# A change to a kernel

A Trainium2 kernel in raw Bass. Each change is traced through the code before it is run; then its result is given, and at the end why.

## The inputs

From the reference program:

~~~python
kernel_name = 'mk_flamingo_gated_d1_seqx_r4_d19e44'
~~~

The reference program's inputs, by name, type and shape:

~~~text
x: float32 [4, 512, 256]
ctx_768: float32 [4, 1024, 192]
g_xattn: float32 [1]
g_ffn: float32 [1]
L0_xattn_Wq: float32 [256, 256]
L0_xattn_bq: float32 [256]
L0_xattn_Wk: float32 [192, 256]
L0_xattn_bk: float32 [256]
L0_xattn_Wv: float32 [192, 256]
L0_xattn_bv: float32 [256]
L0_xattn_Wo: float32 [256, 256]
L0_xattn_bo: float32 [256]
L0_ffn_norm_weight: float32 [256]
L0_ffn_router_w: float32 [8, 256]
L0_ffn_sw1: float32 [256, 1024]
L0_ffn_sb1: float32 [1024]
L0_ffn_sw2: float32 [1024, 256]
L0_ffn_sb2: float32 [256]
L0_ffn_ew1: float32 [8, 256, 1024]
L0_ffn_eb1: float32 [8, 1024]
L0_ffn_ew2: float32 [8, 1024, 256]
L0_ffn_eb2: float32 [8, 256]
~~~

## The kernel

This version passes the check below. Parts that the changes do not touch are left out, as marked.

~~~python
from contextlib import ExitStack
import concourse.bass as bass
from concourse import mybir
ALU = mybir.AluOpType
ACT = mybir.ActivationFunctionType
AX = mybir.AxisListType
F32 = mybir.dt.float32
F32R = mybir.dt.float32r
BF16 = mybir.dt.bfloat16
I32 = mybir.dt.int32
U32 = mybir.dt.uint32
P = 128
LN_EPS, RMS_EPS, TOP_EPS = 1e-5, 1e-8, 1e-6
Z_LOW, Z_HIGH = -88.7, 16.635533
CLAMP = 10000.0
LOGIT_SAFE, V_SAFE = 40.0, 1e24
COMBINE_E = [13, 13, 14, 14, 15, 15]
AHEAD = 6
def flamingo_block(nc, x, ctx_kv, g_xattn, g_ffn, wq, bq, wk, bk, wv, bv, wo, bo,
                   norm_w, router_w, sw1, sb1, sw2, sb2, ew1, eb1, ew2, eb2, out):
    B, NQ, D = x.shape
    _, NK, CK = ctx_kv.shape
    E, _, H = ew1.shape
    HEADS, DH = 16, 16
    PH = P // DH
    SCALE = float(DH) ** -0.5
    QT = NQ // P
    T = B * QT
    KT = NK // P
    KD = D // P
    CH = CK // 2
    HM = H // P
    GROUPS = HEADS // 4
    CHUNK = 2 * P
    SHARED = B * NQ // CHUNK
    SLOTS = (2 * B * NQ - E) // CHUNK + E
    CAP = B * NQ + CHUNK
    S, R = "shared", "routed"
    CHUNKS = [(S, c) for c in range(AHEAD)] + [(R, j) for j in range(SLOTS)] + [(S, c) for c in range(AHEAD, SHARED)]
    SETS = SLOTS + 2
    def set_of(i):
        kind, c = CHUNKS[i]
        return c + 1 if kind == R else 0 if c < AHEAD else SETS - 1
    def last_of(s):
        return max(i for i in range(len(CHUNKS)) if set_of(i) == s)
    PASSES = ((0, 0), (0, 1), (1, 0))
    ROWS = 64 + len(PASSES) * DH
    DEEP = 4
    x_t = x.rearrange("b (t p) d -> b p t d", p=P)
    ctx_t = ctx_kv.rearrange("b (t p) c -> b p t c", p=P)
    out_t = out.rearrange("b (t p) d -> (b t) p d", p=P)
    k_rows = nc.dram_tensor("k_rows", (B, 2, D, NK), F32).ap()
    q_rows = nc.dram_tensor("q_rows", (B, 2, D, NQ), F32).ap()
    slot_x = nc.dram_tensor("slot_x", (E * CAP, D + 1), F32).ap()
    y_tok = nc.dram_tensor("y_tok", (2 * B * NQ + CHUNK, D), F32).ap()
    maxima = nc.dram_tensor("maxima", (B, HEADS // 2, P, 2 * NQ), F32).ap()
    b1_cols = nc.dram_tensor("b1_cols", (E + 1, P, HM), F32).ap()
    with ExitStack() as top:
        def sem(name):
            return top.enter_context(nc.semaphore(name))
        def sb(name, shape, dt=F32, scope=top):
            return scope.enter_context(nc.sbuf_tensor(name, shape, dt))
        x_sb = sb("x_sb", [P, T, D])
        normed = sb("normed", [P, T, D + 1])
        wo_p = [sb(f"wo_p{i}", [P, KD, D], F32R) for i in range(2)]
        ident = sb("ident", [P, P])
        before = sb("before", [P, P])
        ones = sb("ones", [P, P])
        bo_bc = sb("bo_bc", [P, D])
        tanh_g = sb("tanh_g", [P, 2])
        g_bc = sb("g_bc", [P, 2])
        rw_t = sb("rw_t", [P, KD, E])
        iota_e = sb("iota_e", [P, E])
        iota_s = sb("iota_s", [P, SLOTS])
        stat6 = sb("stat6", [P, QT, 6])
        mv = sb("mv", [P, 2, QT, 2])
        rs = sb("rs", [P, 4, QT])
        ra = sb("ra", [P, QT])
        rt = sb("rt", [P, QT])
        ms = sb("ms", [P, QT])
        half_neg = sb("half_neg", [P, QT])
        z_all = sb("z_all", [P, T, 2])
        e_all = sb("e_all", [P, 2, T])
        r_all = sb("r_all", [P, 2, T])
        dest = sb("dest", [P, 2, T], U32)
        flag = sb("flag", [1, 1], I32)
        one = ExitStack()
        k_stack = sb("k_stack", [P, HEADS // 2, NK], F32R, one)
        q_stack = sb("q_stack", [P, HEADS // 2, 2, NQ], F32R, one)
        v_sb = [sb(f"v{n}", [P, KT, HEADS, DH + 1], F32, one) for n in range(B)]
        qkv = ExitStack()
        ctx_raw = sb("ctx_raw", [P, KT, CK], F32, qkv)
        ctx_p = [sb(f"ctx_p{i}", [CH, 2, NK], F32R, qkv) for i in range(2)]
        xn_p = [sb(f"xn_p{i}", [P, KD, NQ], F32R, qkv) for i in range(2)]
        wq_p = [sb(f"wq_p{i}", [P, KD, D], F32R, qkv) for i in range(2)]
        wk_p = [sb(f"wk_p{i}", [CH, 2, D], F32R, qkv) for i in range(2)]
        wv_p = [sb(f"wv_p{i}", [CH, 2, D], F32R, qkv) for i in range(2)]
        bv_bc = sb("bv_bc", [P, 2, D], F32, qkv)
        qk_col = sb("qk_col", [P, 2 * KD], F32, qkv)
        bq_col, bk_col = qk_col[:, 0:KD], qk_col[:, KD:2 * KD]
        head_of = sb("head_of", [P, HEADS + PH], F32R, qkv)
        junk = sb("junk", [P, 512], BF16, qkv)
        v_ss = sb("v_ss", [P, B, KT // 2], F32, qkv)
        norm2 = sb("norm2", [HEADS, B, 3], I32, qkv)
        k_max = sb("k_max", [HEADS, B], F32, qkv)
        qk_max = sb("qk_max", [HEADS, B], F32, qkv)
        checks = sb("checks", [P, 2], F32, qkv)
        v_ok = sb("v_ok", [P, B, KT // 2], F32, qkv)
        raw = ExitStack()
        w_raw = sb("w_raw", [P, 4, 512], F32, raw)
        bias_rows = sb("bias_rows", [P, P], F32, raw)
        b1_all = sb("b1_all", [P, E + 1, HM], F32, raw)
        rw_rows = sb("rw_rows", [E, D], F32, raw)
        head_f = sb("head_f", [P, HEADS + PH], F32, raw)
        raw.close()
        stage_s = [sb(f"stage_s{i}", [P, 512], F32R, qkv) for i in range(DEEP)]
        stage_p = [[sb(f"stage_p{i}{j}", [P, 512], F32R, qkv) for j in range(2)] for i in range(DEEP)]
        qkv.close()
        prob = [[sb(f"prob{k}{i}", [P, 2, NQ], F32, one) for i in range(2)] for k in range(2)]
        clip = [sb(f"clip{i}", [P, 2, NQ], F32, one) for i in range(2)]
        high = [sb(f"high{i}", [P, 2, NQ], F32, one) for i in range(2)]
        is_num = sb("is_num", [P, 2, NQ], F32, one)
        keep = sb("keep", [P, 2], F32, one)
        after_at = ExitStack()
        o_t = sb("o_t", [P, GROUPS, NQ], F32, after_at)
        on = [sb(f"on{i}", [P, HEADS, DH], F32, after_at) for i in range(2)]
        on_p = [[sb(f"on_p{i}{j}", [P, KD, P], F32R, after_at) for j in range(2)] for i in range(2)]
        r_sum = sb("r_sum", [P, HEADS], F32, after_at)
        n_t = sb("n_t", [P, QT, KD, P], F32, after_at)
        nw_bc = sb("nw_bc", [P, D], F32, after_at)
        second = sb("second", [P, QT, D + 1], F32, after_at)
        logits = sb("logits", [P, QT, E], F32, after_at)
        z_c = sb("z_c", [P, QT, E], F32, after_at)
        z_top = sb("z_top", [P, QT, 8], F32, after_at)
        e_top = sb("e_top", [P, QT, 8], U32, after_at)
        mask = [sb(f"mask{i}", [P, QT, E], F32, after_at) for i in range(2)]
        mask_s = sb("mask_s", [P, QT, E], F32, after_at)
        upto = sb("upto", [P, QT + 1, E], F32, after_at)
        pos = sb("pos", [P, QT, E], F32, after_at)
        pick = sb("pick", [P, QT, E], F32, after_at)
        dest_f = sb("dest_f", [P, 2, QT], F32, after_at)
        n_i = sb("n_i", [P, E], I32, after_at)
        n_s = sb("n_s", [P, E], I32, after_at)
        n_slots = sb("n_slots", [P, E], F32, after_at)
        scan = sb("scan", [P, E], F32, after_at)
        scan_2 = sb("scan_2", [P, E], F32, after_at)
        reached = sb("reached", [P, SLOTS, E - 1], F32, after_at)
        pad_f = sb("pad_f", [P, E], F32, after_at)
        last_slot = sb("last_slot", [P, 1], F32, after_at)
        slot_n = sb("slot_n", [P, SLOTS], F32, after_at)
        slot_ef = sb("slot_ef", [P, SLOTS], F32, after_at)
        slot_1st = sb("slot_1st", [P, SLOTS], F32, after_at)
        after_at.close()
        one.close()
        two = ExitStack()
        raw_0 = [sb(f"w{i}_raw0", [P, 2048], F32, two) for i in (1, 2)]
        h_p0 = [sb(f"h_p0{j}", [P, HM, CHUNK], F32R, two) for j in range(2)]
        w1_p0 = [sb(f"w1_p0{j}", [P, KD, H], F32R, two) for j in range(2)]
        h_p1 = [sb(f"h_p1{j}", [P, HM, CHUNK], F32R, two) for j in range(2)]
        w2_p0 = [sb(f"w2_p0{j}", [P, HM, D], F32R, two) for j in range(2)]
        xt_p = [[sb(f"xt_p{i}{j}", [P, KD, CHUNK], F32R, two) for j in range(2)] for i in range(2)]
        h_f = [sb(f"h_f{i}", [P, 2, CHUNK], F32, two) for i in range(2)]
        y_sb = [sb(f"y_sb{i}", [P, 2, D], F32, two) for i in range(2)]
        h_p = [h_p0, h_p1]
        set_0 = dict(raw=raw_0, w1=w1_p0, w2=w2_p0)
        b1_sb = [sb(f"b1_sb{i}", [P, HM], F32, two) for i in range(3)]
        b2_sb = [sb(f"b2_sb{i}", [P, D], F32, two) for i in range(3)]
        zero_rows = sb("zero_rows", [P, 2, D + 1], F32, two)
        y_row = [sb(f"y_row{i}", [P, 2], U32, two) for i in range(4)]
        first = sb("first", [P, E + 1], F32, two)
        first_row = sb("first_row", [P, E], F32, two)
        pad_row = sb("pad_row", [P, E], I32, two)
        slot_e = sb("slot_e", [P, SLOTS], I32, two)
        slot_row = sb("slot_row", [P, SLOTS], I32, two)
        s_top = sb("s_top", [P, T, 2], F32, two)
        s_sum = sb("s_sum", [P, T], F32, two)
        w_top = sb("w_top", [P, T, 2], F32, two)
        x_in = [sb(f"x_in{i}", [P, 2, D + 1], F32, two) for i in range(2)]
        last_1 = ExitStack()
        y_all = [sb(f"y_all{i}", [P, T, D], F32, last_1) for i in range(2)]
        last_1.close()
        set_1 = dict(raw=[sb(f"w{i}_raw1", [P, 2048], F32, two) for i in (1, 2)],
                     w1=[sb(f"w1_p1{j}", [P, KD, H], F32R, two) for j in range(2)],
                     w2=[sb(f"w2_p1{j}", [P, HM, D], F32R, two) for j in range(2)])
        w1_raw = [w["raw"][0][:, :].rearrange("p (k h) -> p k h", k=KD) for w in (set_0, set_1)]
        w2_raw = [w["raw"][1][:, :].rearrange("p (k d) -> p k d", k=HM) for w in (set_0, set_1)]
        w1_p, w2_p = [[w[name] for w in (set_0, set_1)] for name in ("w1", "w2")]
        two.close()
        sc = [top.enter_context(nc.psum_tensor(f"sc{i}", [P, 2, 512], F32)) for i in range(3)]
        pv = top.enter_context(nc.psum_tensor("pv", [P, 512], F32))
        mb = top.enter_context(nc.psum_tensor("mb", [P, 512], F32))
# ... lines 192 to 225 left out
        slow_keep = sem("slow_keep")
        slow_logits = sem("slow_logits")
        stage_out = [sem(f"stage_out{i}") for i in range(DEEP)]
        stack_in = [sem(f"stack_in{h}") for h in range(2)]
        scores_done = sem("scores_done")
        exp_done = sem("exp_done")
        pv_done = sem("pv_done")
# ... lines 233 to 258 left out
        TX, TC, Q, K, V, N = range(6)
        PREP = []
# ... lines 261 to 272 left out
        FILLS = len(PREP)
        STAGED = [(n, kind, j) for n, kind, j in PREP if kind in (Q, K)]
        STAGES = len(STAGED)
        BY_ACT = (TX, TC, Q, K, V)
        def acts(f):
            return sum(kind in BY_ACT for _, kind, _ in PREP[:f + 1])
        def at(n, kind, j):
            return PREP.index((n, kind, j))
        def outs(i, s):
            return 32 * ((s - i + DEEP - 1) // DEEP)
        def stores(i, before_chunk):
            return sum(kind == R for k, (kind, _) in enumerate(CHUNKS) if k % 2 == i and k < before_chunk)
        def prep_bank(f):
            f %= 8
            return sc[f // 2][:, f % 2, :] if f < 6 else pv[:, :] if f == 6 else mb[:, :]
        def norm_staged(n, which):
            return [STAGED.index((n, Q, m) if which == 2 else (n, K, 2 * which + m)) for m in range(KD)]
        def norm_of(s):
            n, kind, j = STAGED[s]
            return at(n, N, 2 if kind == Q else j // 2)
        T1, T2, T3, T4, T5, T6 = range(6)
        POST = ((T1, 0), (T1, 1), (T2, 0), (T1, 2), (T2, 1), (T3, 0), (T1, 3), (T2, 2),
                (T3, 1), (T2, 3), (T3, 2), (T3, 3), (T4, 0), (T4, 1), (T5, 0), (T5, 1), (T6, 0))
        EARLY = 12
        WS = GROUPS * KT
        POST_AT = list(range(EARLY)) + [18, 19, 20, 21, 26]
        NORM_AT = 16
        X, EIGHTHS = "x", 8
        LAST_AT = list(range(EARLY)) + [17, 18, 19, 20, 23]
        LAST_NORM, SLOTS_AT = 14, 30
        COMBINE_AT = [EIGHTHS * (AHEAD + SLOTS) + k for k in COMBINE_E]
        W1_LOW_AT = 1
        def turn_at(i):
            return 5 if i == AHEAD - 1 else 3
        MB = [(X, 0)]
        for at_e in range(len(CHUNKS) * EIGHTHS):
            MB += [(B - 1, i) for i, when in enumerate(LAST_AT) if when == at_e]
            if at_e % EIGHTHS == turn_at(at_e // EIGHTHS) and at_e // EIGHTHS + 1 < len(CHUNKS):
                MB += [(X, at_e // EIGHTHS + 1)]
        SPLIT_1, SPLIT_2 = B * WS - 10, B * WS - 8
        FIRST_X = (B - 1) * len(POST) + 1
        def mb_bank(k):
            return mb[:, :] if k <= FIRST_X or (k - FIRST_X) % 2 == 0 else sc[2][:, 1, :]
        def result_bank(i):
            return pv[:, :] if i % 2 == 0 else sc[2][:, 0, :]
        def mb_count(what):
            return (B - 1) * len(POST) + MB.index(what) + 1
        STACK = 4 * len(PASSES) * 16
        def post_slot(b, s):
            return POST_AT.index(s) if b > 0 and s in POST_AT else None
        def after(n, kind, t):
            i = POST.index((kind, t))
            return n * len(POST) + i + 1 if n < B - 1 else mb_count((n, i))
        CHECKS = HEADS * B + P * B * KT // 2
        def hps(f):
            return sc[f % 4 // 2][:, f % 2, :].rearrange("p (r n) -> p r n", r=2)
        block = top.enter_context(nc.Block())
        @block.sync
        def _(sp):
            def load(dst, src, done):
                sp.dma_start(dst, src).then_inc(done, 16)
# ... lines 334 to 341 left out
            def write_rows(s):
                n, kind, j = STAGED[s]
                m, half = (j, 0) if kind == Q else (j % 2, j // 2)
                rows = (q_rows if kind == Q else k_rows)[n]
                for part in range(2):
                    if part == 0:
                        sp.wait_ge(act_read, acts(at(*STAGED[s])))
                    else:
                        sp.wait_ge(dve_read, at(*STAGED[s]) + 1)
                    sp.dma_start(rows[part, m * P:(m + 1) * P, half * 512:half * 512 + 512],
                                 stage_p[s % DEEP][part][:, :].bitcast(F32)).then_inc(stage_out[s % DEEP], 16)
            def stack_loads(n, h, done):
                pairs = slice(4 * h, 4 * h + 4)
                return [(stack[64 * a + DH * blk:64 * a + DH * blk + DH, pairs, :].bitcast(F32),
                         rows[n, part].rearrange("(pair a d) n -> a d pair n", a=2, d=DH)[a, :, pairs, :], done)
                        for blk, parts in enumerate(((0, 0), (0, 1), (1, 0))) for a in range(2)
                        for rows, stack, part in ((k_rows, k_stack, parts[0]), (q_rows, q_stack[:, :, a], parts[1]))]
            def load_stacks(n, h, done):
                for dst, src, done in stack_loads(n, h, done):
                    load(dst, src, done)
            def next_stacks(n, h):
                sp.wait_ge(scores_done, 2 * KT * ((n - 1) * GROUPS + 2 * h + 2))
                load_stacks(n, h, stack_in[h])
            written = max(norm_staged(0, 2)) + 1
# ... lines 366 to 382 left out
            with sp.If(held < CHECKS):
                pair = 0
                for n in range(B):
                    for g in range(GROUPS):
                        if n >= 1 and g % 2 == 0:
                            sp.wait_ge(slow_scores, 2 * KT * ((n - 1) * GROUPS + g + 2))
                            load_stacks(n, g // 2, slow_stack)
# ... lines 390 to 397 left out
                for n in range(B):
                    for g in range(GROUPS):
                        for i in range(2):
                            if n or g:
                                sp.wait_ge(slow_logits, 2 * KT * (n * GROUPS + g))
                            sp.dma_start(high[i][:, :, :].rearrange("p a n -> p (a n)"),
                                         maxima[n, 2 * g + i]).then_inc(slow_max_in[i], 16)
                        if n + 1 < B and g % 2:
                            next_stacks(n + 1, g // 2)
            with sp.Else():
# ... lines 408 to 410 left out
            def load_w1(s):
                m1 = sw1
                if 0 < s < SETS - 1:
                    e = sp.value_load(slot_e[0:1, s - 1:s], min_val=0, max_val=E - 1)
                    m1 = ew1[bass.ds(e, 1)].rearrange("e d h -> (e d) h")
                if s >= 2:
                    sp.wait_ge(w1_hi, s - 1)
                    sp.wait_ge(w1_lo, s - 1)
                sp.dma_start(w1_raw[s % 2], m1.rearrange("(k p) h -> p k h", p=P)).then_inc(raw1_in[s % 2], 16)
            def load_w2(s):
                m2 = sw2
                if 0 < s < SETS - 1:
                    e = sp.value_load(slot_e[0:1, s - 1:s], min_val=0, max_val=E - 1)
                    m2 = ew2[bass.ds(e, 1)].rearrange("e h d -> (e h) d")
                if s >= 2:
                    sp.wait_ge(w2_hi, s - 1)
                    sp.wait_ge(w2_lo, s - 1)
                sp.dma_start(w2_raw[s % 2], m2.rearrange("(k p) d -> p k d", p=P)).then_inc(raw2_in[s % 2], 16)
            def load_biases(s):
                c1, c2 = b1_cols[0], sb2.rearrange("(a n) -> a n", a=1)
                if 0 < s < SETS - 1:
                    e = sp.value_load(slot_e[0:1, s - 1:s], min_val=0, max_val=E - 1)
                    c1 = b1_cols[1:E + 1][bass.ds(e, 1)].rearrange("e p m -> (e p) m")
                    c2 = eb2[bass.ds(e, 1), :]
                if s >= 3:
                    sp.wait_ge(relu_done, HM // 2 * (last_of(s - 3) + 1))
                    sp.wait_ge(y_read, last_of(s - 3) + 1)
                sp.dma_start(b1_sb[s % 3][:, :], c1).then_inc(biases_in[s % 3], 16)
                sp.dma_start(b2_sb[s % 3][:, :], c2.to_broadcast([P, D])).then_inc(biases_in[s % 3], 16)
            def load_slot(j):
                row = sp.value_load(slot_row[0:1, j:j + 1], min_val=0, max_val=E * CAP - CHUNK)
                if j >= 2:
                    sp.wait_ge(post_read, mb_count((X, CHUNKS.index((R, j - 2)))))
                sp.dma_start(x_in[j % 2][:, :, :],
                             slot_x[bass.ds(row, CHUNK), :].rearrange("(t p) d -> p t d", p=P)
                             ).then_inc(x_in_done[j % 2], 16)
            sp.wait_ge(scores_done, 2 * KT * (B * GROUPS - 2))
            load_w1(0)
            load_w2(0)
# ... lines 450 to 484 left out
        def _(pool):
            count = [0]
            def step(ins):
                count[0] += 1
                ins.then_inc(pool_step, 1)
                pool.wait_ge(pool_step, count[0])
            step(nc.gpsimd.memset(ident[:, :], 0.0))
            step(nc.gpsimd.affine_select(out=ident[:, :], in_=ident[:, :], compare_op=ALU.not_equal,
                                         fill=1.0, base=0, pattern=[[-1, P]], channel_multiplier=1))
            step(nc.gpsimd.memset(head_f[:, :], 1.0))
            step(nc.gpsimd.affine_select(out=head_f[:, :], in_=head_f[:, :], compare_op=ALU.is_ge,
                                         fill=0.0, base=PH * DH, pattern=[[-DH, HEADS + PH]], channel_multiplier=1))
            step(nc.gpsimd.affine_select(out=head_f[:, :], in_=head_f[:, :], compare_op=ALU.is_ge,
                                         fill=0.0, base=DH - 1 - PH * DH, pattern=[[DH, HEADS + PH]],
                                         channel_multiplier=-1))
            step(nc.gpsimd.memset(half_neg[:, :], -0.5))
            nc.gpsimd.tensor_copy(head_of[:, :], head_f[:, :]).then_inc(ident_set, 1)
            pool.wait_ge(ident_set, 1)
            def rsqrt(which, src, eps):
                step(nc.gpsimd.tensor_scalar(ra[:, :], src, eps, None, ALU.add))
                step(nc.gpsimd.tensor_tensor(rs[:, which, :], ra[:, :], half_neg[:, :], ALU.pow))
                step(nc.gpsimd.tensor_tensor(rt[:, :], rs[:, which, :], rs[:, which, :], ALU.mult))
                step(nc.gpsimd.tensor_tensor(rt[:, :], rt[:, :], ra[:, :], ALU.mult))
                step(nc.gpsimd.tensor_scalar(rt[:, :], rt[:, :], -0.5, 1.5, ALU.mult, ALU.add))
                return nc.gpsimd.tensor_tensor(rs[:, which, :], rs[:, which, :], rt[:, :], ALU.mult)
            rounds = [0]
            def wait_stats():
                rounds[0] += 1
                pool.wait_ge(stats_done, rounds[0])
            def norm_x(n):
                wait_stats()
                rsqrt(0, mv[:, 0, :, 1], LN_EPS).then_inc(rstd_done, 1)
                pool.wait_ge(rstd_done, rounds[0])
            def norm_mlp(n):
                wait_stats()
                var = mv[:, 1, :, 1]
                step(rsqrt(1, var, LN_EPS))
                step(nc.gpsimd.tensor_tensor(ms[:, :], rs[:, 1, :], rs[:, 1, :], ALU.mult))
                step(nc.gpsimd.tensor_tensor(ms[:, :], ms[:, :], var, ALU.mult))
                step(rsqrt(2, ms[:, :], RMS_EPS))
                nc.gpsimd.tensor_tensor(rs[:, 3, :], rs[:, 1, :], rs[:, 2, :], ALU.mult).then_inc(rstd_done, 1)
                pool.wait_ge(rstd_done, rounds[0])
            norm_x(0)
            step(nc.gpsimd.memset(q_stack[0:64, :, 1, :].bitcast(F32), 0.0))
            step(nc.gpsimd.memset(q_stack[32:64, :, 0, :].bitcast(F32), 0.0))
            step(nc.gpsimd.memset(k_stack[32:64, :, :].bitcast(F32), 0.0))
            nc.gpsimd.memset(q_stack[64:P, :, 0, :].bitcast(F32), 0.0).then_inc(zeros_set, 1)
            pool.wait_ge(zeros_set, 1)
            step(nc.gpsimd.memset(before[:, :], 1.0))
            step(nc.gpsimd.affine_select(out=before[:, :], in_=before[:, :], compare_op=ALU.is_gt,
                                         fill=0.0, base=0, pattern=[[1, P]], channel_multiplier=-1))
            step(nc.gpsimd.memset(ones[:, :], 1.0))
            step(nc.gpsimd.iota(iota_e[:, :], pattern=[[1, E]], base=0, channel_multiplier=0,
                                allow_small_or_imprecise_dtypes=True))
            step(nc.gpsimd.iota(iota_s[:, :], pattern=[[1, SLOTS]], base=0, channel_multiplier=0,
                                allow_small_or_imprecise_dtypes=True))
            step(nc.gpsimd.iota(normed[:, :, D].bitcast(I32), pattern=[[P, T]], base=0, channel_multiplier=1))
            for v in v_sb:
                step(nc.gpsimd.memset(v[:, :, :, DH:DH + 1], 1.0))
            pool.nop().then_inc(consts_set, 1)
            for n in range(1, B):
                norm_x(n)
            pool.wait_ge(tanh_done, 1)
            step(nc.gpsimd.tensor_scalar(bo_bc[:, :], bo_bc[:, :], tanh_g[:, 0:1], None, ALU.mult))
            for n in range(B):
                pool.wait_ge(xn_done, n + 1)
                at_rows = x_sb[:, n * QT:(n + 1) * QT, :]
                nc.gpsimd.tensor_tensor(at_rows, at_rows, bo_bc[:, :].unsqueeze(1).to_broadcast([P, QT, D]),
                                        ALU.add).then_inc(bo_added, 1)
            pool.wait_ge(flag_done, 1)
            held = pool.value_load(flag[0:1, 0:1], min_val=0, max_val=CHECKS)
            with pool.If(held < CHECKS):
                for pair in range(B * GROUPS * 2):
                    pool.wait_ge(slow_high, pair + 1)
                    both = high[pair % 2][:, :, :].rearrange("p a n -> p (a n)")
                    nc.gpsimd.partition_all_reduce(both, both, P, bass.bass_isa.ReduceOp.max).then_inc(slow_max, 1)
                pool.wait_ge(slow_num, 1)
                nc.gpsimd.partition_all_reduce(keep[:, 1:2], keep[:, 0:1], P,
                                               bass.bass_isa.ReduceOp.max).then_inc(slow_keep, 1)
            with pool.Else():
                pass
            def w2_low(s):
                pool.wait_ge(w2_hi, s + 1)
                if s >= 2:
                    pool.wait_ge(y_done, last_of(s - 2) + 1)
                nc.gpsimd.tensor_tensor(w2_p[s % 2][1][:, :, :], w2_raw[s % 2],
                                        w2_p[s % 2][0][:, :, :].bitcast(F32), ALU.subtract).then_inc(w2_lo, 1)
            def scatter_y(i):
                pool.wait_ge(y_read, i + 1)
                if i > AHEAD:
                    pool.wait_ge(y_out[(i - 1) % 2], 32 * stores((i - 1) % 2, i))
                for t in range(2):
                    pool.indirect_dma_start(out=y_tok, out_offset=bass.IndirectOffsetOnAxis(ap=y_row[i % 4][:, t:t + 1], axis=0),
                                            in_=y_sb[i % 2][:, t, :], in_offset=None).then_inc(y_out[i % 2], 16)
            for n in range(B):
                norm_mlp(n)
                if n == B - 2:
                    w2_low(0)
                pool.wait_ge(dest_done, n + 1)
                for t in range(n * QT, (n + 1) * QT):
                    for c in range(2):
                        pool.indirect_dma_start(out=slot_x, out_offset=bass.IndirectOffsetOnAxis(ap=dest[:, c, t:t + 1], axis=0),
                                                in_=normed[:, t, :] if c == 0 else second[:, t - n * QT, :],
                                                in_offset=None).then_inc(scattered, 16)
            for s in range(1, SETS):
                i = AHEAD + s - 3
                if i >= AHEAD:
                    scatter_y(i)
                w2_low(s)
            scatter_y(AHEAD + SLOTS - 1)
        @block.scalar
        def _(act):
            def row(v):
                return v.rearrange("(a n) -> a n", a=1).to_broadcast([P, v.shape[0]])
            nb = HM * (E + 1)
            for dst, src in ((bias_rows[nb:nb + KD, :], bq.rearrange("(k p) -> k p", p=P)),
                             (bias_rows[nb + KD:nb + 2 * KD, :], bk.rearrange("(k p) -> k p", p=P)),
                             (bias_rows[0:HM, :], sb1.rearrange("(m p) -> m p", p=P)),
                             (bias_rows[HM:nb, :], eb1.rearrange("e (m p) -> (e m) p", p=P)),
                             (rw_rows[:, :], router_w)):
                act.dma_start(dst, src).then_inc(loaded_bias, 16)
            for dst, src in ((bv_bc[:, 0, :], row(bv)), (bv_bc[:, 1, :], row(bv)), (bo_bc[:, :], row(bo)),
                             (g_bc[:, 0:1], row(g_xattn)), (g_bc[:, 1:2], row(g_ffn))):
                act.dma_start(dst, src).then_inc(loaded_small, 16)
            act.wait_ge(b1_read, 2)
            act.dma_start(b1_cols.rearrange("s p m -> p s m"), b1_all[:, :, :]).then_inc(b1_out, 16)
            s = 0
            for f, (n, kind, j) in enumerate(PREP):
                if kind == N:
                    continue
                act.wait_ge(fill_done, f + 1)
                bank = prep_bank(f)
                if kind == TX:
                    last = nc.scalar.activation(xn_p[0][:, j, :], bank, ACT.Copy)
                elif kind == TC:
                    k, half = j % 2, j // 2
                    last = nc.scalar.activation(ctx_p[0][:, k, half * 512:half * 512 + 512],
                                                bank[0:CH, :], ACT.Copy)
                elif kind == V:
                    act.wait_ge(act_read, acts(f) - 1)
                    last = nc.scalar.activation(junk[:, :], bank, ACT.Square, accum_out=v_ss[:, n, j:j + 1])
                else:
                    bias = bq_col[:, j:j + 1] if kind == Q else bk_col[:, j % 2:j % 2 + 1]
                    if s == 0:
                        act.wait_ge(b1_out, 16)
                        act.wait_ge(w_split, 4)
                    if s >= DEEP:
                        act.wait_ge(fill_done, norm_of(s - DEEP) + 1)
                        act.wait_ge(stage_out[s % DEEP], outs(s % DEEP, s))
                    nc.scalar.activation(stage_s[s % DEEP][:, :], bank, ACT.Square, bias=bias)
                    last = nc.scalar.activation(stage_p[s % DEEP][0][:, :], bank, ACT.Identity, bias=bias)
                    s += 1
                last.then_inc(act_read, 1)
                if (kind, j) == (TC, 3) and n + 1 < B:
                    act.dma_start(ctx_raw[:, :, :], ctx_t[n + 1]).then_inc(loaded_ctx, 16)
            act.wait_ge(loaded_small, 16 * 5)
            nc.scalar.activation(tanh_g[:, :], g_bc[:, :], ACT.Tanh).then_inc(tanh_done, 1)
            def w1_high(s):
                act.wait_ge(raw1_in[s % 2], 16 * (s // 2 + 1))
                if s >= 2:
                    act.wait_ge(h_done, HM // 2 * (last_of(s - 2) + 1))
                nc.scalar.activation(w1_p[s % 2][0][:, :, :], w1_raw[s % 2], ACT.Copy).then_inc(w1_hi, 1)
            def w2_high(s):
                act.wait_ge(raw2_in[s % 2], 16 * (s // 2 + 1))
                if s >= 2:
                    act.wait_ge(y_done, last_of(s - 2) + 1)
                nc.scalar.activation(w2_p[s % 2][0][:, :, :], w2_raw[s % 2], ACT.Copy).then_inc(w2_hi, 1)
            def exponentials(ready):
                for u in range(2 * B * WS):
                    w = u // 2
                    if u == 2 * SPLIT_1:
                        w1_high(0)
                    if u == 2 * SPLIT_2:
                        w2_high(0)
                    act.wait_ge(ready, u + 1)
                    if w >= 2:
                        act.wait_ge(pv_done, w - 1)
                    if ready is scores_done:
                        nc.scalar.activation(prob[w % 2][u % 2][:, :, :], sc[u % 3][:, :, :], ACT.Exp,
                                             scale=SCALE).then_inc(exp_done, 1)
                    else:
                        nc.scalar.activation(prob[w % 2][u % 2][:, :, :], clip[u % 2][:, :, :],
                                             ACT.Exp).then_inc(exp_done, 1)
            act.wait_ge(flag_done, 1)
            held = act.value_load(flag[0:1, 0:1], min_val=0, max_val=CHECKS)
            with act.If(held < CHECKS):
                exponentials(slow_logits)
            with act.Else():
                exponentials(scores_done)
            for i, (chunk, c) in enumerate(CHUNKS):
                s = set_of(i)
                act.wait_ge(biases_in[s % 3], 32 * (s // 3 + 1))
                for q in range(HM // 2):
                    f = i * (HM // 2) + q
                    act.wait_ge(h_done, f + 1)
                    if f >= 2:
                        act.wait_ge(h_split, f - 1)
                    for m in (2 * q, 2 * q + 1):
                        last = nc.scalar.activation(h_f[f % 2][:, m % 2, :], hps(f)[:, m % 2, :], ACT.Relu,
                                                    bias=b1_sb[s % 3][:, m:m + 1])
                    if chunk == S:
                        for m in (2 * q, 2 * q + 1):
                            last = nc.scalar.activation(h_p[i % 2][0][:, m, :], hps(f)[:, m % 2, :], ACT.Relu,
                                                        bias=b1_sb[s % 3][:, m:m + 1])
                    last.then_inc(relu_done, 1)
                    if q == 1 and i == last_of(s) and s + 1 < SETS:
                        w1_high(s + 1)
                    if q == 2 and s > 0 and set_of(i - 1) != s:
                        w2_high(s)
                    if q == 3 and i == AHEAD:
                        act.wait_ge(dest_done, B)
                        nc.scalar.activation(s_top[:, :, :], z_all[:, :, :], ACT.Exp, scale=-1.0).then_inc(exp_z, 1)
        @block.vector
        def _(dve):
            v = nc.vector
            count = [0]
            def step(ins):
                count[0] += 1
                ins.then_inc(dve_step, 1)
                return count[0]
            def settle():
                dve.wait_ge(dve_step, count[0])
            def split(hi, lo, src):
                step(v.tensor_copy(hi, src))
                settle()
                return v.tensor_tensor(lo, src, hi.bitcast(F32), ALU.subtract)
            fill = [0]
            def filled():
                if fill[0]:
                    dve.wait_ge(post_read, fill[0])
                fill[0] += 1
                dve.wait_ge(post_done, fill[0])
                return mb_bank(fill[0])
            def stats(which, tile, t):
                step(v.bn_stats(stat6[:, t, :], x_sb[:, tile, :]))
                settle()
                return v.bn_aggr(mv[:, which, t, :], stat6[:, t, :])
            stat_rounds = [0]
            def ln_x_stats(n):
                dve.wait_ge(loaded_x[n], 16)
                for t in range(QT):
                    last = stats(0, n * QT + t, t)
                    if t < QT - 1:
                        step(last)
                last.then_inc(stats_done, 1)
                stat_rounds[0] += 1
            def ln_x(n):
                dve.wait_ge(rstd_done, stat_rounds[0])
                for t in range(QT):
                    last = v.tensor_scalar(normed[:, n * QT + t, 0:D], x_sb[:, n * QT + t, :], mv[:, 0, t, 0:1],
                                           rs[:, 0, t:t + 1], ALU.subtract, ALU.mult)
                    if t < QT - 1:
                        step(last)
                last.then_inc(xn_done, 1)
            def prep(f):
                n, kind, j = PREP[f]
                bank = prep_bank(f)
                if kind == N:
                    dve.wait_ge(fill_done, f + 1)
                else:
                    dve.wait_ge(act_read, acts(f))
                if kind == TX:
                    last = v.tensor_tensor(xn_p[1][:, j, :], bank, xn_p[0][:, j, :].bitcast(F32), ALU.subtract)
                elif kind == TC:
                    k, cols = j % 2, slice(j // 2 * 512, j // 2 * 512 + 512)
                    last = v.tensor_tensor(ctx_p[1][:, k, cols], bank[0:CH, :], ctx_p[0][:, k, cols].bitcast(F32),
                                           ALU.subtract)
                elif kind == N:
                    last = v.tensor_reduce(norm2[:, n, j:j + 1], bank[0:HEADS, :].bitcast(I32), AX.X,
                                           ALU.max)
                elif kind == V:
                    last = v.tensor_tensor(v_sb[n][:, 2 * j:2 * j + 2, :, 0:DH].rearrange("p t h d -> p (t h) d"),
                                           bank.rearrange("p (h d) -> p h d", d=DH),
                                           bv_bc[:, :, :].rearrange("p t (h d) -> p (t h) d", d=DH), ALU.add)
                else:
                    s = STAGED.index((n, kind, j))
                    if s >= DEEP:
                        dve.wait_ge(stage_out[s % DEEP], outs(s % DEEP, s))
                    bias = bq_col[:, j:j + 1] if kind == Q else bk_col[:, j % 2:j % 2 + 1]
                    last = v.scalar_tensor_tensor(stage_p[s % DEEP][1][:, :], bank, bias,
                                                  stage_p[s % DEEP][0][:, :].bitcast(F32), ALU.add, ALU.subtract)
                last.then_inc(dve_read, 1)
            def check():
                dve.wait_ge(dve_read, FILLS)
                step(v.tensor_tensor(k_max[:, :].bitcast(I32), norm2[:, :, 0], norm2[:, :, 1], ALU.max))
                step(v.memset(checks[:, :], 0.0))
                settle()
                step(v.tensor_tensor(qk_max[:, :], k_max[:, :], norm2[:, :, 2].bitcast(F32), ALU.mult))
                settle()
                step(v.tensor_scalar(qk_max[:, :], qk_max[:, :], (LOGIT_SAFE / SCALE) ** 2, None, ALU.is_le))
                settle()
                step(v.tensor_reduce(checks[0:HEADS, 0:1], qk_max[:, :], AX.X, ALU.add))
                step(v.tensor_scalar(v_ok[:, :, :], v_ss[:, :, :], V_SAFE, None, ALU.is_le))
                settle()
                v.tensor_reduce(checks[:, 1:2], v_ok[:, :, :], AX.XY, ALU.add).then_inc(checks_done, 1)
                dve.wait_ge(checks_sum, 1)
                v.tensor_reduce(checks[0:1, 0:1], mb[0:1, 0:2], AX.X, ALU.add).then_inc(checks_done, 1)
                dve.wait_ge(checks_done, 2)
                step(v.memset(pv[:, :], 0.0))
                for i in range(DEEP):
                    dve.wait_ge(stage_out[i], outs(i, STAGES))
                v.tensor_copy(flag[:, :], checks[0:1, 0:1]).then_inc(flag_done, 1)
            def post(n, i):
                kind, t = POST[i]
                bank = filled()
                tile = n * QT + t
                if kind == T1:
                    o4 = bank[:, :].rearrange("p (h c) -> p h c", h=HEADS)
                    step(v.reciprocal(r_sum[:, :], o4[:, :, DH]))
                    settle()
                    v.tensor_tensor(on[t % 2][:, :, :], o4[:, :, 0:DH],
                                    r_sum[:, :].unsqueeze(2).to_broadcast([P, HEADS, DH]),
                                    ALU.mult).then_inc(post_read, 1)
                elif kind == T2:
                    src = bank[:, 0:KD * P].rearrange("p (k n) -> p k n", k=KD)
                    split(on_p[t % 2][0][:, :, :], on_p[t % 2][1][:, :, :], src).then_inc(post_read, 1)
                elif kind == T3:
                    dve.wait_ge(bo_added, n + 1)
                    v.scalar_tensor_tensor(x_sb[:, tile, :], bank[:, 0:D], tanh_g[:, 0:1],
                                           x_sb[:, tile, :], ALU.mult, ALU.add).then_inc(post_read, 1)
                    dve.wait_ge(post_read, fill[0])
                    last = stats(1, tile, t)
                    if t < QT - 1:
                        step(last)
                    else:
                        last.then_inc(stats_done, 1)
                        stat_rounds[0] += 1
                elif kind == T4:
                    v.tensor_copy(n_t[:, 2 * t:2 * t + 2, :, :], bank[:, :].rearrange("p (t k n) -> p t k n", t=2, k=KD)
                                  ).then_inc(post_read, 1)
                elif kind == T5:
                    v.tensor_copy(logits[:, 2 * t:2 * t + 2, :],
                                  bank[:, 0:2 * E].rearrange("p (t e) -> p t e", t=2)).then_inc(post_read, 1)
                    if t == 1:
                        dve.wait_ge(post_read, fill[0])
                        top_two(n)
                else:
                    places(n, bank)
            def top_two(n):
                rows = slice(n * QT, (n + 1) * QT)
                step(v.tensor_scalar(z_c[:, :, :], logits[:, :, :], Z_LOW, Z_HIGH, ALU.max, ALU.min))
                settle()
                for t in range(QT):
                    step(v.max(z_top[:, t, :], z_c[:, t, :]))
                settle()
                for t in range(QT):
                    step(v.max_index(e_top[:, t, :], z_top[:, t, :], z_c[:, t, :]))
                step(v.tensor_copy(z_all[:, rows, :], z_top[:, :, 0:2]))
                settle()
                step(v.tensor_copy(e_all[:, :, rows].rearrange("p c t -> p t c"), e_top[:, :, 0:2]))
                settle()
                for c in range(2):
                    step(v.tensor_tensor(mask[c][:, :, :], iota_e[:, :].unsqueeze(1).to_broadcast([P, QT, E]),
                                         e_all[:, c, rows].unsqueeze(2).to_broadcast([P, QT, E]), ALU.is_equal))
# ... lines 839 to 909 left out
            def norm_mlp(n):
                dve.wait_ge(rstd_done, stat_rounds[0])
                dve.wait_ge(loaded_nw, 16)
                for t in range(QT):
                    step(v.tensor_scalar(normed[:, n * QT + t, 0:D], x_sb[:, n * QT + t, :], mv[:, 1, t, 0:1],
                                         rs[:, 3, t:t + 1], ALU.subtract, ALU.mult))
                settle()
                at_rows = normed[:, n * QT:(n + 1) * QT, 0:D]
                v.tensor_tensor(at_rows, at_rows, nw_bc[:, :].unsqueeze(1).to_broadcast([P, QT, D]),
                                ALU.mult).then_inc(normed_done, 1)
# ... lines 920 to 930 left out
            for f, (n, kind, j) in enumerate(PREP):
                if (kind, j) == (TC, 2):
                    ln_x(n)
                if n + 1 < B and (kind, j) == (V, 3):
                    ln_x_stats(n + 1)
                prep(f)
# ... lines 937 to 939 left out
            def heads_out(b, g):
                at = b * GROUPS + g
                dve.wait_ge(pv_done, (at + 1) * KT)
                v.tensor_copy(o_t[:, g, :], pv[:, :]).then_inc(pv_read, 1)
            def split_x(i):
                bank = filled()
                if CHUNKS[i][0] == R:
                    dve.wait_ge(y_out[i % 2], 32 * stores(i % 2, i - 3))
                    step(v.tensor_copy(y_row[i % 4][:, :], x_in[CHUNKS[i][1] % 2][:, :, D].bitcast(U32)))
                if i >= 2:
                    dve.wait_ge(h_done, (i - 1) * HM // 2)
                src = bank[:, :].rearrange("p (k n) -> p k n", k=KD)
                split(xt_p[i % 2][0][:, :, :], xt_p[i % 2][1][:, :, :], src).then_inc(post_read, 1)
            def w1_low(s):
                dve.wait_ge(w1_hi, s + 1)
                v.tensor_tensor(w1_p[s % 2][1][:, :, :], w1_raw[s % 2],
                                w1_p[s % 2][0][:, :, :].bitcast(F32), ALU.subtract).then_inc(w1_lo, 1)
            def fast_attention():
                for b in range(B):
                    for s in range(WS):
                        if (i := post_slot(b, s)) is not None:
                            post(b - 1, i)
                        if b >= 1 and s == NORM_AT:
                            norm_mlp(b - 1)
                        if b * WS + s == SPLIT_1 + 2:
                            w1_low(0)
                        if b * WS + s == B * WS - 1:
# ... lines 967 to 969 left out
            def general_attention():
                slow = [0]
                def slowly(ins):
                    slow[0] += 1
                    ins.then_inc(slow_step, 1)
                    dve.wait_ge(slow_step, slow[0])
# ... lines 976 to 999 left out
                for b in range(B):
                    for s in range(WS):
                        w = b * WS + s
                        for i in range(2):
                            u = 2 * w + i
                            if s % KT == 0:
                                dve.wait_ge(slow_max_in[i], 16 * (b * GROUPS + s // KT + 1))
                                slowly(v.tensor_scalar(high[i][:, :, :], high[i][:, :, :], keep[:, 0:1], None, ALU.mult))
                            dve.wait_ge(scores_done, u + 1)
                            if u >= 2:
                                dve.wait_ge(exp_done, u - 1)
# ... lines 1011 to 1013 left out
                            v.tensor_tensor(clip[i][:, :, :], clip[i][:, :, :], high[i][:, :, :],
                                            ALU.subtract).then_inc(slow_logits, 1)
                        if w == B * WS - 1:
                            w1_low(0)
# ... lines 1018 to 1049 left out
            def split_h(i, q):
                f = i * (HM // 2) + q
                dve.wait_ge(relu_done, f + 1)
                hi, lo = (h_p[i % 2][k][:, 2 * q:2 * q + 2, :] for k in range(2))
                if CHUNKS[i][0] == R:
                    last = split(hi, lo, h_f[f % 2][:, :, :])
                else:
                    last = v.tensor_tensor(lo, h_f[f % 2][:, :, :], hi.bitcast(F32), ALU.subtract)
                last.then_inc(h_split, 1)
# ... lines 1059 to 1075 left out
            def combine(t):
                dve.wait_ge(gathered[t // 4], 32)
                for i in range(2):
                    last = v.scalar_tensor_tensor(x_sb[:, t, :], y_all[i][:, t, :], w_top[:, t, i:i + 1],
                                                  x_sb[:, t, :], ALU.mult, ALU.add)
                    if i == 0:
                        step(last)
                        settle()
                last.then_inc(combined, 1)
# ... lines 1085 to 1090 left out
            for i in range(len(CHUNKS)):
                s = set_of(i)
                for q in range(EIGHTHS):
# ... lines 1094 to 1099 left out
                    if at_e == SLOTS_AT:
                        dve.wait_ge(dest_done, B)
                        slots()
                    if q == turn_at(i) and i + 1 < len(CHUNKS):
                        split_x(i + 1)
                    if q < HM // 2:
                        split_h(i, q)
                    if q == W1_LOW_AT and i == last_of(s) and s + 1 < SETS:
                        w1_low(s + 1)
                    if i == AHEAD + 1 and q == 4:
                        weights_of_two()
                    for _ in range(COMBINE_AT.count(at_e)):
# ... lines 1112 to 1119 left out
        def _(pe):
            mm = nc.tensor.matmul
            def product(dst, lhs, rhs, parts=KD):
                todo = [(k, a, b) for k in range(parts) for a, b in PASSES]
                for i, (k, a, b) in enumerate(todo):
                    last = mm(dst, lhs(a, k), rhs(b, k), start=(i == 0), stop=(i == len(todo) - 1))
                return last
            fill = [0]
            def bank():
                fill[0] += 1
                last = fill[0] - (1 if fill[0] <= FIRST_X else 2)
                if last > 0 and fill[0] != FIRST_X + 1:
                    pe.wait_ge(post_read, last)
                return mb_bank(fill[0])
# ... lines 1134 to 1204 left out
            def score(dst, i, a, g, kt):
                return mm(dst[:, a, :], k_stack[0:ROWS, 2 * g + i, kt * P:(kt + 1) * P],
                          q_stack[0:ROWS, 2 * g + i, a, :], start=True, stop=True)
            def slow_at(b, g, i, kt):
                pair = (b * GROUPS + g) * 2 + i
                return 1 + pair * (1 + 5 * KT - 1) + 1 + 5 * (kt - 1) + 1
            def scores(w):
                b, g, kt = w // WS, w % WS // KT, w % KT
                if kt == 0:
                    pe.wait_ge(stack_in[g // 2], STACK * (b + 1))
                for i in range(2):
                    u = 2 * w + i
                    if u >= 3:
                        pe.wait_ge(exp_done, u - 2)
                    for a in range(2):
                        last = score(sc[u % 3], i, a, g, kt)
                    last.then_inc(scores_done, 1)
            def values(w):
                b, g, kt = w // WS, w % WS // KT, w % KT
                gg = b * GROUPS + g
                if kt == 0 and gg >= 1:
                    pe.wait_ge(pv_read, gg)
                pe.wait_ge(exp_done, 2 * w + 2)
                for j in range(4):
                    last = mm(pv[32 * j:32 * j + DH + 1, :], v_sb[b][:, kt, 4 * g + j, :],
                              prob[w % 2][j // 2][:, j % 2, :], start=(kt == 0), stop=(kt == KT - 1))
                last.then_inc(pv_done, 1)
# ... lines 1232 to 1259 left out
            def fast_attention():
                scores(0)
                for b in range(B):
                    for s in range(WS):
                        w = b * WS + s
                        if w + 1 < B * WS:
                            scores(w + 1)
                        values(w)
                        if (i := post_slot(b, s)) is not None:
                            post(b - 1, i)
                        if w == B * WS - 2:
                            turn_x(0)
# ... lines 1272 to 1336 left out
            for i in range(len(CHUNKS)):
                for q in range(EIGHTHS):
                    for k, when in enumerate(LAST_AT):
                        if when == EIGHTHS * i + q:
                            post(B - 1, k)
                    if q == turn_at(i) and i + 1 < len(CHUNKS):
                        turn_x(i + 1)
                    if q < HM // 2:
# ... lines 1345 to 1349 left out
_INS = ['x', 'ctx_768', 'g_xattn', 'g_ffn', 'L0_xattn_Wq', 'L0_xattn_bq', 'L0_xattn_Wk', 'L0_xattn_bk',
# ... lines 1351 to 1353 left out
def kernel(**inputs):
# ... lines 1355 to 1359 left out
    for name in _INS:
        a = np.ascontiguousarray(inputs[name])
        arrays[f"in_{name}"] = a
        args.append(nc.dram_tensor(f"in_{name}", a.shape, mybir.dt.from_np(a.dtype), kind="ExternalInput").ap())
    out = nc.dram_tensor("out", inputs["x"].shape, F32, kind="ExternalOutput").ap()
# ... lines 1365 to 1368 left out
~~~

## The check

Each version is built for the chip and then run in the instruction-level simulator with its race detector on. The run must end, and the outputs must be finite and agree with the reference within bounds. A version can fail by a data race, a semaphore race, a deadlock, NaN or inf, wrong values, a read of memory that it has not written, or a refusal by the build. The simulator fills memory that was never written with NaN and refuses most reads of bytes that still belong to an earlier tile.

## Change 1, to the kernel above

~~~diff
--- before.py
+++ after.py
@@ -13,7 +13,7 @@
 LN_EPS, RMS_EPS, TOP_EPS = 1e-5, 1e-8, 1e-6
 Z_LOW, Z_HIGH = -88.7, 16.635533
 CLAMP = 10000.0
-LOGIT_SAFE, V_SAFE = 40.0, 1e24
+LOGIT_SAFE, V_SAFE = 1.0, 1e24
 COMBINE_E = [13, 13, 14, 14, 15, 15]
 AHEAD = 6
 def flamingo_block(nc, x, ctx_kv, g_xattn, g_ffn, wq, bq, wk, bk, wv, bv, wo, bo,
~~~

### Trace

1. The diff has one hunk. It alters the module constant `LOGIT_SAFE` from 40.0 to 1.0; `V_SAFE` stays 1e24. Among the printed lines it is used once, in `check()`, as `(LOGIT_SAFE / SCALE) ** 2`, on `qk_max [HEADS, B]`. Through `flag` it decides which branch runs: `held < CHECKS` or the Else. No shape, bank, semaphore or index changes.

2. The new immediate. `DH = 16`, so `SCALE = 0.25`. The bound was (160)^2 = 25600 and becomes (4)^2 = 16. It is an fp32 immediate of a `tensor_scalar` with `ALU.is_le`, the same form as before, so the build sees nothing new. `qk_max` holds max|k|^2 times max|q|^2 per head, a bound on the squared logit before scaling. With q and k entries of order one, each squared norm is about 16 and the product is far above 16. With small weights the product could stay below. The inputs' scale is not printed, so both branches must be considered, the slow one as the likely one.

3. Does every engine take the same branch? `checks[0:1, 0:1]` is copied to `flag`, then `flag_done` is raised; act and pool wait `flag_done` 1 before `value_load`. `min_val=0, max_val=CHECKS` holds, since a count of passed tests can only fall. A failed head gives a sum below `CHECKS`, so the slow branch is consistent. The reads of sp, pe and dve are left out.

4. Score ring on the slow branch. DVE waits `scores_done` u+1 and, from u = 2, `exp_done` u-1. At u = 2 it needs exp 0 finished, and exp 0 read `clip[0]`, the buffer reused. At u = 3 PE waits `exp_done` 1; exp 0 followed `slow_logits` 1, which followed the DVE chain through `clip[0]`, so `sc[0]` is free if the left-out DVE lines are its only reader. The last unit has the same distances.

5. Can ACT and DVE wait on each other? ACT waits `slow_logits` u+1 and `pv_done` w-1. For w = 2 it needs values(0), which needs `exp_done` 2, both already issued. DVE at u = 4 needs `exp_done` 3, reached when units 0 to 2 are exponentiated. No cycle appears in these lines.

6. Reuse of `high`. For group index G = n*GROUPS+g, sp waits `slow_logits` 2*KT*G before overwriting `high[i]`. Each group raises 2*KT, and the subtract that raises it is the last reader. DVE waits `slow_max_in[i]` 16*(G+1), one DMA per group per i. With a single load in flight per semaphore, the full 16 is meaningful, as the Trainium skill's DMA page requires.

7. Could sp block on `next_stacks`? At n = 0, g = 1, `high` for group 1 is issued first, then sp waits `scores_done` 2*KT*2. Groups 0 and 1 both have their maxima, so PE reaches it. At g = 3 the wait is 2*KT*4 and group 3's maxima are issued. For the last batch nothing is loaded. `STACK = 4*3*16 = 192`; one half-load is 3*2*2 = 12 DMAs, 192 counts, so `STACK*(b+1)` matches. How batch 0 is reloaded after the maxima pass lies in left-out lines.

8. Pool reductions. Each waits `slow_high` pair+1 and works in place on `high[pair % 2]`; the loop count is `B*GROUPS*2`. The increment is on the reduction itself. GpSimd touches SBUF only, as the skill's PSUM page demands. The final reduction into `keep[:, 1:2]` waits `slow_num`.

9. The hand-over to the MLP. `load_w1(0)` waits `scores_done` 2*KT*(B*GROUPS-2). The maxima pass counts `slow_scores` instead, so this threshold is not met early. `w1_high(0)` and `w2_high(0)` sit in `exponentials` for both branches, and `w1_low(0)` is present in `general_attention` too, after the last `slow_logits`. The counts `w1_hi` and `w1_lo` therefore end alike.

10. Values. The slow branch subtracts a maximum before `ACT.Exp` and does not pass `scale=SCALE`; the scaling must occur in the left-out clip lines. Softmax is unchanged by a common shift, so a smaller threshold alters rounding rather than meaning. The body of the maxima pass is left out and is not guessed at.

11. Weighing. The change lowers a dispatch bound and adds no access. The riskiest newly exercised access is the overwrite of `high[i]` by the `maxima` DMA, closed by `sp.wait_ge(slow_logits, 2 * KT * (n * GROUPS + g))`. The remaining risk is an untraced fault in the slow branch. The forecast is a pass, by either branch.

Verdict before the run: it passes the check (chance of passing: 85 in 100).

### Result

The version deadlocked.

~~~text
DeadlockException: Deadlock detected!
simulate(): machine quiescent with 42 timeline(s) still parked — deadlock:
  core 0 I-11003: parked on SemWait { wait: SyncWait { sync_type: semaphore, id: 146, ant_name: Some("scores_done"), wait_mode: sem_ge_imm, wait_value: Some(239), wait_reg: None }, receive_overhead_ns: 11 }
  core 0 I-15800: parked on SemWait { wait: SyncWait { sync_type: semaphore, id: 147, ant_name: Some("exp_done"), wait_mode: sem_ge_imm, wait_value: Some(238), wait_reg: None }, receive_overhead_ns: 29 }
  core 0 I-2734: parked on SemWait { wait: SyncWait { sync_type: semaphore, id: 167, ant_name: Some("w2_hi"), wait_mode: sem_ge_imm, wait_value: Some(1), wait_reg: None }, receive_overhead_ns: 35 }
[cut]
~~~

## Trying a fix

The numbers fit `KT` = 8 and `B` = 4, so `2 * SPLIT_1` is 236. In the slow branch ACT has issued units 0 to 235 and calls `w1_high(0)`, which needs `raw1_in` 16. `load_w1(0)` follows the whole `sp.If`, whose last group first waits for `slow_logits` 240. DVE has reached 238 and waits for `scores_done` 239. PE likely sits in `values(118)`, waiting for `exp_done` 238, and ACT owes those exponentials. Pool's `w2_hi` 1 comes from `w2_high(0)`, behind the same stall. The lowered `LOGIT_SAFE` merely selects this branch. ACT must hold no weight split before the last logits; `w2_high(0)` at unit 240 is moved too. Moving ACT's calls needs no rearrangement of sp's loads, and DVE's `w1_low(0)` already follows its last logits.

~~~diff
--- before.py
+++ after.py
@@ -653,7 +653,7 @@
                 for u in range(2 * B * WS):
                     w = u // 2
-                    if u == 2 * SPLIT_1:
+                    if ready is scores_done and u == 2 * SPLIT_1:
                         w1_high(0)
-                    if u == 2 * SPLIT_2:
+                    if ready is scores_done and u == 2 * SPLIT_2:
                         w2_high(0)
                     act.wait_ge(ready, u + 1)
@@ -670,4 +670,6 @@
             with act.If(held < CHECKS):
                 exponentials(slow_logits)
+                w1_high(0)
+                w2_high(0)
             with act.Else():
                 exponentials(scores_done)
~~~

ACT now finishes all 256 slow exponentials without needing sp's weights, so `slow_logits` reaches 240, sp issues the last maxima and then both loads. DVE's `w1_low(0)` waits only after raising its last logits, and `w1_hi` and `w2_hi` each still get one increment. No memory or fast-branch order changes. The risk is a left-out wait that needs pool's delayed `w2_low(0)` during attention, or a second fault in the rest of the slow branch; a pass is more likely. Chance of passing: 79 in 100.

The patched version passed the check.

The run confirms that the slow branch, still selected by `LOGIT_SAFE` 1.0, now ends with right values; the patched version was not run on a chip. The patch cures the fault by placing both splits after the last slow exponential. The parked waits of ACT and sp are not in the printed part of the message; their places follow from the printed code and the counts. "ACT must hold no weight split before the last logits" is too strong: from unit 238 on, `slow_logits` can reach 240. Loading before sp's last-group wait would also do. PE's place is a guess at left-out lines.

## Why change 1 failed

The rule is the code's own wait cycle: a consumer may not stop for a load that its issuing queue reaches only after a wait that cannot be met without that consumer's later work. Here sp's wait is on DVE's `slow_logits`, and DVE needs ACT's later exponentials to raise it. Before the change, the 40.0 threshold likely kept the run in the fast branch, where sp has no loop over the maxima. A chip taking the slow branch would hang too; the Trainium skill's "Debugging Trainium Hangs" lists unsatisfiable semaphore waits as a cause.

The trace in hindsight. Step 9 failed: it noted that `w1_high(0)` sits in `exponentials` for both branches and compared only final counts. It never set `act.wait_ge(raw1_in[s % 2], 16 * (s // 2 + 1))` against sp's program order. Step 5's "No cycle" covered only early units and left out that wait.

Steps 6 and 11 took `sp.wait_ge(slow_logits, 2 * KT * (n * GROUPS + g))` purely as protection for `high`, and step 7 asked only whether sp could block on `next_stacks`. The last value of that wait lies 2\*KT = 16 units before the end, while ACT stops 20 before and DVE can run two units past ACT, to 18 before the end. B cancels, so the distances alone show the deadlock. The `scores_done` threshold in step 9 was beside the point, since sp never reaches it.

The kernel before change 1 contains the same cycle in its slow branch. The patched version leaves the fast branch's two split points where they were.

To carry over. When a changed threshold activates another branch, follow each engine's program order to its last trips. Compare the iteration where a consumer waits for a prefetch with the last wait that its issuing queue must pass first.
